# A change to a kernel

A Trainium2 kernel in raw Bass. Each change is traced through the code before it is run; then its result is given, and at the end why.

## The inputs

The reference program's inputs, by name, type and shape:

~~~text
L0_attn_x: float32 [16, 256, 128]
L0_attn_W_theta: float32 [32, 128]
L0_attn_W_phi: float32 [32, 128]
L0_attn_W_g: float32 [128, 128]
L0_ffn_w1_w: float32 [512, 128]
L0_ffn_w1_s: float32 [512]
L0_ffn_w2_w: float32 [512, 128]
L0_ffn_w2_s: float32 [512]
L0_ffn_h1_w: float32 [512, 512]
L0_ffn_h1_s: float32 [512]
L0_ffn_h2_w: float32 [512, 512]
L0_ffn_h2_s: float32 [512]
L0_ffn_w3_w: float32 [128, 512]
L0_ffn_w3_s: float32 [128]
L1_attn_W_Q: float32 [128, 128]
L1_attn_W_K: float32 [128, 128]
L1_attn_W_V: float32 [128, 128]
L1_attn_W_O: float32 [128, 128]
L1_ffn_Wr: float32 [8, 128]
L1_ffn_A: float32 [8, 64, 128]
L1_ffn_Bw: float32 [8, 128, 64]
~~~

## The kernel

This version passes the check below. Parts that the changes do not touch are left out, as marked.

~~~python
from contextlib import ExitStack
from dataclasses import dataclass, field
import numpy as np
import concourse.bass as bass
from concourse import mybir
F32 = mybir.dt.float32
F32R = mybir.dt.float32r
BF16 = mybir.dt.bfloat16
ALU = mybir.AluOpType
ACT = mybir.ActivationFunctionType
AX = mybir.AxisListType.X
NB = 16
S = 256
D = 128
HID = 512
NC = 8
TC = 512
NH = 16
DHEAD = 8
EPS = 1e-5
NEG = -1.0e30
SCALE = float(1.0 / np.sqrt(np.float32(DHEAD)))
PARTS = [(0, 1024), (1024, 2048), (2048, 3072), (3072, 4352), (4352, 5632)]
NEEDED = (1, 3, 5)
@dataclass
class Step:
    name: str
    n: int
    c: int = 0
    j: int = 0
    h: int = 0
    u: int = 0
    g: int = 0
    s: int = 0
    kind: str = ""
    b: int = 0
    b2: int = 0
    i: int = 0
    x: int = 0
    emptied: list = field(default_factory=list)
    emptied2: list = field(default_factory=list)
    given: object = None
    src: object = None
    at: dict = field(default_factory=dict)
    done: float = 0.0
TAKES = {
    "cast_v": [("V", 0.85, 0.95)], "cast_a": [("A", 1.1, 1.2)], "low": [("V", 1.3, 1.4)], "scan": [("A", 1.1, 1.2)],
    "second_parts": [("V", 0.4, 0.5)], "flag": [("P", 0.2, 0.3), ("V", 0.1, 0.15)], "mark": [("P", 0.1, 0.1)],
    "masks": [("G", 2.5, 2.5)],
    "stat": [("V", 1.19, 1.28)], "power": [("G", 1.34, 1.38)], "scaled": [("V", 0.07, 0.15)],
    "norm": [("V", 0.51, 0.6), ("G", 1.54, 1.57)], "norm_v": [("V", 0.75, 0.83)], "norm_a": [("A", 1.54, 1.65)],
    "xtf": [("P", 0.36, 0.6), ("A", 0.48, 0.59), ("V", 0.6, 0.69)], "xta": [("P", 0.36, 0.6), ("A", 0.48, 0.59)],
    "xtp": [("P", 0.36, 0.6), ("A", 0.48, 0.59)],
    "up_first": [("P", 2.7, 2.85)], "up": [("P", 0.92, 1.07)], "silu": [("A", 0.57, 0.68)], "mul": [("V", 0.66, 0.75)],
    "split": [("A", 0.49, 0.6), ("V", 0.6, 0.69)], "hid": [("P", 0.92, 1.07)], "gelu": [("A", 0.69, 0.66)],
    "down": [("P", 0.92, 1.07)], "y": [("A", 0.57, 0.67)], "back": [("P", 0.37, 0.6), ("V", 0.6, 0.68)],
    "fuse": [("P", 0.25, 0.35), ("A", 0.2, 0.3)], "gram": [("P", 0.99, 1.06), ("A", 0.26, 0.36)],
    "half": [("P", 0.5, 0.57), ("A", 0.26, 0.36)], "fold": [("P", 0.5, 0.57), ("A", 0.26, 0.36)],
    "att0": [("P", 1.08, 1.15), ("V", 0.6, 0.68)],
    "table": [("P", 1.1, 1.3), ("V", 0.6, 0.68)], "logit": [("P", 0.37, 0.55), ("V", 0.85, 0.95)],
    "tanh": [("A", 0.09, 0.2)], "gate": [("V", 0.14, 0.23)], "pick": [("G", 2.75, 2.82)], "pick_b": [("G", 1.25, 1.3)],
    "expert": [("P", 0.42, 0.6), ("V", 0.33, 0.41)],
    "qk": [("P", 0.95, 1.02), ("V", 1.9, 2.05)], "turned": [("G", 1.23, 1.27)],
    "cast0": [("A", 0.52, 0.62), ("S", 0.95, 0.95), ("D", 2.5)], "rest0": [("G", 1.11, 1.16)],
    "cast1": [("A", 0.52, 0.62), ("S", 0.95, 0.95), ("D", 2.5)],
    "rest1": [("G", 1.12, 1.16), ("S", 0.95, 0.95), ("D", 2.3)], "reloc": [("S", 2.95, 2.95), ("D", 5.0)],
    "value": [("P", 0.83, 1.05), ("A", 0.48, 0.59)], "vexp": [("A", 0.31, 0.41)], "ones": [("S", 2.4, 2.4), ("D", 6.0)],
    "pass1": [("P", 0.29, 0.46), ("V", 0.868, 0.95)], "peak": [("V", 0.14, 0.22), ("A", 0.13, 0.24), ("G", 0.2, 0.26)],
    "max_out": [("P", 0.22, 0.29), ("V", 0.2, 0.27), ("S", 1.18, 1.18), ("D", 3.8)],
    "pass2": [("P", 0.17, 0.34), ("A", 0.69, 0.81), ("G", 0.59, 0.63)],
    "weigh": [("P", 0.69, 0.78)], "weighed": [("P", 0.69, 0.78), ("A", 0.27, 0.38)],
    "upright": [("P", 0.45, 0.6), ("V", 0.65, 0.73)],
    "flat": [("P", 0.27, 0.44), ("A", 0.27, 0.38)], "proj": [("P", 0.64, 0.71), ("V", 0.33, 0.41)], "store": [("S", 0.9, 0.9)],
    "half_stat": [("V", 0.85, 1.0)], "half_power": [("G", 0.8, 0.8)], "half_norm": [("V", 0.5, 0.6)],
    "half_xt": [("P", 0.3, 0.44), ("A", 0.27, 0.38)], "half_expert": [("P", 0.45, 0.71), ("V", 0.33, 0.42)],
    "half_store": [("S", 0.9, 0.9)],
    "lone": [("P", 0.25, 0.4), ("A", 0.15, 0.2)], "lone_x": [("P", 0.4, 0.55), ("A", 0.15, 0.2)],
    "lone_m": [("P", 0.2, 0.35), ("V", 0.1, 0.16)], "lone_g": [("P", 0.5, 0.6), ("V", 1.0, 1.1)],
    "lone_power": [("G", 0.7, 0.7)], "lone_df": [("V", 0.07, 0.15)],
}
HOPS = {"P": 0.06, "V": 0.04, "A": 0.04, "G": 0.08, "S": 0.05}
COMES = {"stat": [3.5], "cast_v": [5.6, 12.6], "cast_a": [7.1, 8.5, 10.6]}
BESIDE = ("norm",)
TILES = {"pass1": "h", "pass2": "h", "weigh": "q", "weighed": "q", "max_out": "q"}
TABLES = {"silu": "silu", "gelu": "gelu", "pass2": "exp"}
AHEAD = 0.0
STAY = 0.0
WEIGH = 5.9
KEPT = 5
SLOTS = 8
QUEUED = 1.0
LEAD = 20
LONE = 4.0
FILLED = 0.65
QUEUE = [(0, 0), (0, 1), (0, 2), (0, 3), (0, 4), (1, 0), (0, 5), (0, 6), (0, 7),
         (1, 1), (1, 2), (1, 3), (1, 4), (1, 5), (1, 6), (1, 7)]
class Ring:
    def __init__(self, ids):
        self.ids, self.i = list(ids), -1
        self.free = {k: [] for k in self.ids}
    def get(self, order):
        while True:
            for k in range(len(self.ids)):
                i = self.ids[(self.i + 1 + k) % len(self.ids)]
                free = self.free[i]
                if free is not None and order.left(free) <= order.clock["P"] + AHEAD:
                    self.i = self.ids.index(i)
                    self.free[i] = None
                    return i, free
            yield
class Banks:
    def __init__(self, free):
        self.free, self.ids = free, [6, 7]
    def get(self, order):
        while True:
            for i in self.ids:
                free = self.free[i]
                if free is not None and order.left(free) <= order.clock["P"] + AHEAD:
                    self.free[i] = None
                    return i, free
            yield
class Order:
    def __init__(self):
        self.steps, self.count = [], {}
        self.clock = dict.fromkeys("PVAGS", 0.0)
        self.lnr = Ring(range(3))
        self.xtr = Ring(range(2))
        self.bank = [[] for _ in range(8)]
        self.sr = Banks(self.bank)
        self.gr = Ring(range(3))
        self.l0r = Ring(range(1))
        self.moer = Ring(range(2))
        self.xpr = Ring(range(2))
        self.rope = Ring(range(1))
        self.yr = Ring(range(1))
        self.jobs = []
        self.l0_done = set()
        self.queue = list(QUEUE)
        self.ups = 0
        self.opened = False
        self.last_down = {}
        self.dead = []
        self.first = None
        self.turn = {"prep": 0, "reloc": 0, "peaks": 0, "probs": 0, "weigh": 0}
        self.qfree = [None] * KEPT
        self.vfree = [None] * KEPT
        self.otfree = [[], []]
        self.vqfree = [[], []]
        self.vcfree = [[], []]
        self.hmfree = []
        self.pbfree = [[] for _ in range(SLOTS)]
        self.outs = [0] * NC
        self.added, self.picked = set(), {}
        self.into = [0, 0]
# ... lines 155 to 158 left out
    def put(self, name, **k):
        n = self.count.get(name, 0)
        self.count[name] = n + 1
        if name in ("up", "hid", "down"):
            self.into[k["s"]] += 1
            self.lasts = k["s"]
        elif name == "xtf":
            self.into[k["s"]] = 0
        st = Step(name, n, **k)
        self.steps.append(st)
        src = list(st.src) if isinstance(st.src, (list, tuple)) else [st.src]
        if name in ("hid", "down"):
            src = src[st.x:st.x + 2]
        ready = max([s.at["A"] if s.name in ("cast0", "cast1") else s.done for s in src if s is not None]
                    + [self.left(st.emptied)])
        later = self.left(st.emptied2)
        if n < len(COMES.get(name, ())):
            ready = max(ready, COMES[name][n])
        t = ready
        late = name + "_late" if self.dead and name + "_late" in TAKES else name
        if name == "up" and not self.opened:
            late = "up_first"
        for i, (eng, us, *way) in enumerate(TAKES[late]):
            if eng == "D":
                t += us
                continue
            if eng == "P":
                kind = TILES.get(name, "f")
                self.clock["P"] += 0.094 * (kind != self.pe)
                self.pe = kind
            if eng == "A":
                table = "gelu" if name == "tanh" and self.table == "silu" else TABLES.get(name, self.table)
                self.clock["A"] += 1.29 * (table != self.table)
                self.table = table
            if i or name == "up":
                t = max(t, later - 0.45 * (name == "up"))
            s0 = max((ready if name in BESIDE else t) + HOPS[eng], self.clock[eng])
            if eng == "P":
                self.fill(s0)
                self.idle_from = s0 + us
            self.note(eng, s0, s0 + us, name)
            self.clock[eng] = s0 + us
            t = st.at[eng] = s0 + way[0]
        st.done = max([t] + [st.at[e] for e in st.at if name in BESIDE])
        return st
    def fill(self, t):
        free = {b: f for b, f in enumerate(self.bank) if f}
        if not free or not self.opened:
            return
        each = 0.06 if self.count.get("masks") else 0.23
        b = min(free, key=lambda b: self.left(free[b]))
        n = int((t - max(self.idle_from, self.left(free[b]) + 0.06) - 0.15) * FILLED / each)
        if n > 1:
            self.note("P", max(self.idle_from, self.left(free[b]) + 0.06), max(self.idle_from, self.left(free[b]) + 0.06) + each * n, "keep")
            k = self.count.get("keep", 0)
            self.count["keep"] = k + 1
            self.steps.insert(-1, Step("keep", k, x=n, b=b, kind="w" if each > 0.1 else "", emptied=free[b]))
    def note(self, eng, a, z, name):
        pass
    def left(self, steps):
        return max([s.at["A"] if s.name == "pass2" else s.at["V"] - 0.25 if s.name == "logit" else s.done
                    for s in steps or []] + [0.0])
    def add(self, prio, job, tiles="f"):
        self.jobs.append((prio, len(self.steps), job, tiles))
    def run(self):
        while self.jobs:
            n = len(self.steps)
            self.jobs.sort(key=lambda j: ((j[0]() if callable(j[0]) else j[0]) - STAY * (j[3] == self.pe), j[1]))
            for j in list(self.jobs):
                if next(j[2], "end") == "end":
                    self.jobs.remove(j)
                if len(self.steps) > n:
                    break
            else:
                self.clock["P"] += 0.1
                assert self.clock["P"] < 1e4, "no job can go on"
    def until(self, t):
        while self.clock["P"] + AHEAD < t:
            yield
    def single(self):
        while True:
            ok = [b for b in range(6) if self.bank[b] is not None and self.left(self.bank[b]) <= self.clock["P"] + AHEAD]
            if ok:
                b = min(ok, key=lambda b: self.left(self.bank[b]))
                free, self.bank[b] = self.bank[b], None
                return b, free
            yield
    def pair(self, eng):
        while True:
            for b in (4, 2, 0):
                if self.clock[eng] < self.clock["P"] + QUEUED and self.bank[b] is not None and self.bank[b + 1] is not None and self.left(self.bank[b] + self.bank[b + 1]) <= self.clock["P"] + AHEAD:
                    return b
            yield
    def layer_norm(self, kind, c, src):
        i, free = yield from self.lnr.get(self)
        st = self.put("stat", kind=kind, c=c, i=i, emptied=free, src=src)
        yield from self.until(st.done - 0.5)
        st = self.put("power", kind=kind, c=c, i=i, src=st)
        yield from self.until(st.done - 0.3)
        if kind == "n":
            st = self.put("scaled", c=c, i=i, src=st)
        nm = self.put("norm_a" if kind == "n" else "norm", kind=kind, c=c, i=i, src=st)
        yield from self.until(nm.done)
        return i, nm
# ... lines 263 to 285 left out
    def feed(self, s, box):
        p, c = box["ffn"]
        while not self.opened:
            yield
        while p and c not in self.l0_done:
            yield
        i, nm = yield from self.layer_norm("f", c, None)
        b, free = yield from self.sr.get(self)
        xt = self.put("xtf", c=c, s=s, i=i, b=b, emptied=free, src=nm)
        self.lnr.free[i] = [xt]
        self.sr.free[b] = [xt]
        box["xt"] = xt
    def next_feed(self, s):
        if not self.queue:
            return None
        box = {"ffn": self.queue.pop(0)}
        self.add(1, self.begin(box) if box["ffn"] == QUEUE[0] else self.feed(s, box))
        return box
    def rank(self, s):
        return 3 - 0.01 * self.into[s]
    def stream(self, s):
        box = self.next_feed(s)
        while box:
            p, c = box["ffn"]
            first = (p, c) == QUEUE[0]
            while "xt" not in box:
                yield
            xt = box["xt"]
# ... lines 314 to 328 left out
            for j in range(4):
# ... lines 330 to 338 left out
                self.bank[b], self.bank[b2] = [si], [h]
                if last is not None:
                    parts.append(self.put("split", c=c, j=j - 1, s=s, g=0, i=last.i, src=last))
                    self.gr.free[last.i] = [parts[-1]]
# ... lines 343 to 375 left out
            self.add(2.85, self.ending(p, c, b, mm))
        if self.first is None:
            self.first = s
        self.dead.append(mm)
    def ending(self, p, c, b, mm):
        _, free = yield from self.yr.get(self)
        y = self.put("y", c=c, b=b, src=mm, emptied=free)
        self.bank[b] = [y]
        yield from self.until(y.done)
        b, free = yield from self.sr.get(self)
        bk = self.put("back", c=c, b=b, emptied=free, src=y)
        self.sr.free[b] = [bk]
        self.yr.free[0] = [bk]
        self.add(2, self.first_moe(c, bk) if p else self.attn0(c, bk))
    def normed_T(self, kind, c, src):
        yield from self.until(src.done - 0.5)
        i, nm = yield from self.layer_norm(kind, c, src)
        x, xfree = yield from self.xtr.get(self)
        b, free = yield from self.sr.get(self)
        xt = self.put("xta", c=c, i=i, x=x, b=b, emptied=free, emptied2=xfree, src=nm)
        self.lnr.free[i] = [xt]
        self.sr.free[b] = [xt]
        yield from self.until(xt.done)
        return x, xt
# ... lines 400 to 426 left out
    def moe(self, c, src, kind):
# ... lines 428 to 435 left out
        gt = self.put("gate", c=c, i=n, src=gt)
        while kind == "n" and c >= NC - 3 and self.turn["probs"] < NB:
            yield
        wb = self.put("pick", c=c, i=n, src=gt, given=lg)
# ... lines 440 to 449 left out
    def first_moe(self, c, src):
        o = yield from self.moe(c, src, "m")
        yield from self.prepare(c, o)
    def prepare(self, c, src):
        sr = self.sr
        while self.turn["prep"] != c:
            yield
        yield from self.until(src.done - 0.5)
# ... lines 458 to 466 left out
        for side in (1, 0):
            if a is not None:
                yield from self.until(a.at["G"] - 1.0)
            b, free = yield from sr.get(self)
# ... lines 471 to 478 left out
                a = self.put(rest, c=c, g=side, src=a)
        self.rope.free[0] = []
        b, free = yield from sr.get(self)
        va = self.put("value", c=c, x=x, b=b, emptied=free)
        sr.free[b] = [va]
        self.xpr.free[x] = [va]
        for h in range(2):
            self.add(2.5, self.attend(2 * c + h, a, va))
        if c >= NC - 2:
            self.add(LONE, self.lone(c, x, xt))
    def lone(self, c, x, xt):
        while len(self.dead) < 2:
            yield
        sr, i, mm = self.sr, c - NC + 4, xt
        for name in ("lone", "lone_x", "lone_m", "lone_g"):
            yield from self.until(mm.done)
            b, free = yield from sr.get(self)
            mm = self.put(name, c=c, x=x, i=i, b=b, emptied=free, src=mm)
            sr.free[b] = [mm]
            if name == "lone_x":
                self.added.add(c)
        lg = mm
        for name in ("lone_power", "lone_df", "tanh", "gate"):
            yield from self.until(mm.done - 0.3)
            mm = self.put(name, c=c, i=i, src=mm)
        while self.turn["probs"] < 2 * c - 4:
            yield
        self.picked[c] = [self.put("pick", c=c, i=i, src=mm, given=lg), self.put("pick_b", c=c, i=i, src=mm)]
    def opening(self):
        for n in range(KEPT):
            m = 1 if n < 3 else 2
            while len(self.dead) < m:
                yield
            yield from self.until(self.dead[m - 1].done)
            if m == 2:
                self.sr.ids = [6, 7, 5, 4]
            self.qfree[n] = [self.dead[m - 1]]
            self.vfree[n] = [self.put("ones", i=n, x=m, src=self.dead[m - 1])]
    def attend(self, u, prep, va):
        while self.turn["reloc"] != u or self.qfree[u % KEPT] is None:
            yield
        yield from self.until(max(self.left(self.qfree[u % KEPT]), prep.done - 0.5))
        rl = self.put("reloc", u=u, c=u // 2, emptied=self.qfree[u % KEPT], src=prep)
        self.qfree[u % KEPT] = None
        self.turn["reloc"] += 1
        self.add(self.lead, self.peaks(u, rl), "h")
        while self.vfree[u % KEPT] is None:
            yield
        yield from self.until(self.left(self.vfree[u % KEPT]))
        self.put("vexp", u=u, src=va, emptied=self.vfree[u % KEPT])
        self.vfree[u % KEPT] = None
    def lead(self):
        return 5.5 if self.count.get("pass1", 0) < self.count.get("pass2", 0) + LEAD else 6.5
    def peaks(self, u, rl):
        while self.turn["peaks"] != u:
            yield
        yield from self.until(rl.done)
        for i in range(8):
            k = yield from self.pair("V")
            p1 = self.put("pass1", u=u, g=i, src=rl, b=k, emptied=self.bank[k] + self.bank[k + 1])
            self.bank[k] = self.bank[k + 1] = [p1]
            yield
        self.turn["peaks"] += 1
        self.add(5.2, self.maxima(u, p1))
    def maxima(self, u, p1):
        yield from self.until(p1.done - 0.3)
        pk = self.put("peak", u=u, src=p1, emptied=self.hmfree)
        yield from self.until(pk.done)
        b, free = yield from self.sr.get(self)
        mx = self.put("max_out", u=u, b=b, emptied=free, src=pk)
        self.hmfree = [mx]
        self.sr.free[b] = [mx]
        yield from self.until(mx.done)
        self.add(6, self.probs(u, mx), "h")
    def probs(self, u, mx):
        while self.turn["probs"] != u or len(self.dead) < 2:
            yield
        ps = []
        self.add(WEIGH, self.weigher(u, ps), "q")
        for i in range(8):
            while self.pbfree[i % SLOTS] is None:
                yield
            k = yield from self.pair("A")
            p2 = self.put("pass2", u=u, g=i, b=k, src=mx, emptied=self.bank[k] + self.bank[k + 1],
                          emptied2=self.pbfree[i % SLOTS])
            self.pbfree[i % SLOTS] = None
            self.bank[k] = self.bank[k + 1] = [p2]
            ps.append(p2)
            if i < 7:
                yield
        self.qfree[u % KEPT] = [p2]
        self.turn["probs"] += 1
        if u == NB - 1:
            self.sr.ids = [6, 7, 5, 4, 3, 2, 1, 0]
    def weigher(self, u, ps):
        while self.turn["weigh"] != u:
            yield
        for g in range(4):
            while len(ps) < 2 * g + 2:
                yield
            yield from self.until(ps[2 * g + 1].done)
            if g % 2 == 0:
                while self.otfree[u % 2] is None:
                    yield
                b, free = yield from self.sr.get(self)
                w = self.put("weigh", u=u, g=g, b=b, emptied=free)
            else:
                w = self.put("weighed", u=u, g=g, b=b, emptied2=self.otfree[u % 2], src=w)
                self.otfree[u % 2] = [] if g < 3 else None
                self.sr.free[b] = [w]
            self.pbfree[2 * g % SLOTS] = self.pbfree[(2 * g + 1) % SLOTS] = [w]
            if g < 3:
                yield
        self.turn["weigh"] += 1
        self.vfree[u % KEPT] = [w]
        self.add(6.6, self.fin(u, w))
    def fin(self, u, w):
        yield from self.until(w.done)
        while self.vqfree[u % 2] is None:
            yield
        vqfree, self.vqfree[u % 2] = self.vqfree[u % 2], None
        b, free = yield from self.sr.get(self)
        o = self.put("upright", u=u, b=b, emptied=free, emptied2=vqfree, src=w)
        self.sr.free[b] = [o]
        self.otfree[u % 2] = [o]
        while self.vcfree[u % 2] is None:
            yield
        yield from self.until(o.done)
        b, free = yield from self.sr.get(self)
        on = self.put("flat", u=u, b=b, emptied=free, emptied2=self.vcfree[u % 2], src=o)
        self.vqfree[u % 2] = self.sr.free[b] = [on]
        self.vcfree[u % 2] = None
        yield from self.until(on.done)
        while u // 2 >= NC - 2 and u // 2 not in self.added:
            yield
        b, free = yield from self.sr.get(self)
# ... lines 615 to 626 left out
    def half_moe(self, u, src):
# ... lines 628 to 640 left out
        yield from self.until(xt.done)
        while c not in self.picked:
            yield
        pk = self.picked[c][u % 2]
# ... lines 645 to 649 left out
    def lay(self):
        self.add(lambda: self.rank(0), self.stream(0))
        self.add(lambda: self.rank(1), self.stream(1))
        self.add(4, self.opening())
        self.run()
class Once:
    def __init__(self, e, seen=None):
        self.e, self.seen = e, dict(seen or {})
    def wait_ge(self, sem, n):
        if n > 0 and self.seen.get(id(sem), 0) < n:
            self.e.wait_ge(sem, n)
            self.seen[id(sem)] = n
def build(nc, I, out):
    order = Order()
    with ExitStack() as ctx:
        def sb(name, shape, dt=F32):
            return ctx.enter_context(nc.sbuf_tensor(name, shape, dt))
        def sem(name):
            return ctx.enter_context(nc.semaphore(name))
        X = sb("X", [128, 32, D])
        IDN = sb("IDN", [128, 128])
        IDB = sb("IDB", [128, 128], BF16)
        IM = sb("IM", [128, 2, 128], BF16)
        MK = sb("MK", [128, 2, 2, 128], BF16)
        SC = sb("SC", [128, 17])
        TH = sb("TH", [32, 2, 128])
        PG = sb("PG", [128, 128])
        WR = sb("WR", [128, 8])
        WQ = sb("WQ", [128, 3, 128])
        WO = sb("WO", [128, 128])
        COS = sb("COS", [128, S])
        SIN = sb("SIN", [128, S])
        MHALF = sb("MHALF", [128, 4])
        ST = sb("ST", [128, 3, 4, 6])
        MV = sb("MV", [128, 3, 4, 2])
        VE = sb("VE", [128, 3, 4])
        RS = sb("RS", [128, 3, 4])
        NR = sb("NR", [128, 3, 4])
        XN = sb("XN", [128, 3, 4, 128])
        XT = sb("XT", [128, 2, TC])
        TOP = sb("TOP", [128, 4, 2, 8])
        WHO = sb("WHO", [128, 4, 2, 8], mybir.dt.uint32)
        BOTH = sb("BOTH", [1, 4, 2, 2], mybir.dt.uint32)
        DF = sb("DF", [128, 4, 2])
        TT = sb("TT", [128, 4, 2])
        GS = sb("GS", [128, 4, 2, 2])
        PT = sb("PT", [128, 8, 128])
        WT = sb("WT", [128, 2, 128])
        WB = sb("WB", [128, 2, 2, 128])
        MEAN = sb("MEAN", [128, 1])
        LV, LX, LC, LE, LR = (sb(n, [128, 2, 2]) for n in ("LV", "LX", "LC", "LE", "LR"))
        FL = sb("FL", [128, 5])
        FS = sb("FS", [128, 6])
        FI = sb("FI", [1, 1], mybir.dt.int32)
        Y = sb("Y", [128, TC])
        AT = sb("AT", [128, 128])
        CG = sb("CG", [128, 2, 128])
        T1 = sb("T1", [128, 2, 128])
        T2 = sb("T2", [128, 2, 128])
        XP = sb("XP", [128, 2, TC])
        AE = XT[:, 0, :].rearrange("p (k d) -> p k d", k=4)
        BT = XT[:, 1, :].rearrange("p (k d) -> p k d", k=4)
        MASKS = XP[:, 0, :].rearrange("p (k d) -> p k d", k=4)
        RA = sb("RA", [128, 2, TC])
        MX = sb("MX", [128, 2, 4, NH])
        PK = sb("PK", [128, 2, 2, NH])
        HM = sb("HM", [128, 2, 2, NH], BF16)
        MT = sb("MT", [32, 2, S], BF16)
        def staged(stack, name, shape, dt=F32):
            return stack.enter_context(nc.sbuf_tensor(name, shape, dt))
        early = ExitStack()
        W5 = staged(early, "W5", [128, 5632])
        early.close()
        VS = sb("VS", [128, 32, 128])
        CB = sb("CB", [128, 2, 3, TC], BF16)
        first = ExitStack()
        XH, XL, PH_, PL_ = {}, {}, {}, {}
        for s in (order.first, 1 - order.first):
            XH[s] = staged(first, f"XH{s}", [128, TC], F32R)
            XL[s] = staged(first, f"XL{s}", [128, TC], F32R)
            for k in "ab":
                PH_[s, k] = staged(first, f"{k}h{s}", [128, 4 * TC], F32R)
                PL_[s, k] = staged(first, f"{k}l{s}", [128, 4 * TC], F32R)
        G = staged(first, "G", [128, 3, TC])
        WH = staged(first, "WH", [128, 5632], F32R)
        WL = staged(first, "WL", [128, 5632], F32R)
        first.close()
        QS, KS, VA = {}, {}, {}
        for n in range(KEPT):
            QS[n] = sb(f"QS{n}", [128, 8, S], BF16)
            KS[n] = sb(f"KS{n}", [128, 8, S], BF16)
            VA[n] = sb(f"VA{n}", [128, 2, NH, 32])
        PB = sb("PB", [128, SLOTS, 3, 2, 128])
        OT = [sb(f"OT{n}", [128, 2, S]) for n in range(2)]
        VC = sb("VC", [128, 2, S])
        VQ = sb("VQ", [128, 2, 2, 128])
        RC = sb("RC", [128, 2 * NH])
        WBL = sb("WBL", [128, 2, 2, 128])
        PSA = ctx.enter_context(nc.psum_tensor("PSA", [128, 8, 512], F32))
        DQ = nc.dram_tensor("dq", [NB, 6, 2, 8, 8, S], BF16)
        DKK = nc.dram_tensor("dk", [NB, 6, 2, 8, 8, S], BF16)
        s_w = [sem(f"s_w{i}") for i in range(5)]
        s_id, s_sc, s_rest = sem("s_id"), sem("s_sc"), sem("s_rest")
        s_x = [sem(f"s_x{i}") for i in range(NC)]
        s_dk = [[sem(f"s_dq{c}"), sem(f"s_dk{c}")] for c in range(2)]
        s_one = [sem(f"s_one{u}") for u in range(KEPT)]
        s_far = [sem(f"s_far{u}") for u in range(KEPT)]
        s_qs = [sem(f"s_qs{u}") for u in range(KEPT)]
        s_m = [sem(f"s_m{u}") for u in range(KEPT)]
        v_first = sem("v_first")
        a_hm, g_hm = sem("a_hm"), sem("g_hm")
        g_ve = sem("g_ve")
        s_out, p_up_right, p_flat, v_vq, a_vc = (sem(n) for n in ("s_out", "p_up_right", "p_flat", "v_vq", "a_vc"))
        p_xtf, p_up, p_hid, p_down, p_back = (sem(n) for n in ("p_xtf", "p_up", "p_hid", "p_down", "p_back"))
        p_xta, p_fuse, p_gram, p_half, p_fold, p_att0 = (
            sem(n) for n in ("p_xta", "p_fuse", "p_gram", "p_half", "p_fold", "p_att0"))
        p_logit, p_table, p_expert, p_xtp, p_qk = (sem(n) for n in ("p_logit", "p_table", "p_expert", "p_xtp", "p_qk"))
        p_value, p_max, p_pass1, p_pass2, p_weigh = (
            sem(n) for n in ("p_value", "p_max", "p_pass1", "p_pass2", "p_weigh"))
        p_proj, p_flag = sem("p_proj"), sem("p_flag")
        p_half_xt, p_half_expert, a_half_xt = (sem(n) for n in ("p_half_xt", "p_half_expert", "a_half_xt"))
        v_half_stat, v_half_ve, v_half_xn = (sem(n) for n in ("v_half_stat", "v_half_ve", "v_half_xn"))
        g_half_rs = sem("g_half_rs")
        p_lone, a_lone, p_lone_x, a_lone_x, p_lone_m, v_lone = (
            sem(n) for n in ("p_lone", "a_lone", "p_lone_x", "a_lone_x", "p_lone_m", "v_lone"))
        p_lone_g, v_lone_top, v_lone_who, v_lone_both, v_lone_df, g_lone, v_lone_scaled = (
            sem(n) for n in ("p_lone_g", "v_lone_top", "v_lone_who", "v_lone_both", "v_lone_df", "g_lone", "v_lone_scaled"))
        a_xh, a_silu, a_gelu, a_hi, a_y, a_wh = (sem(n) for n in ("a_xh", "a_silu", "a_gelu", "a_hi", "a_y", "a_wh"))
        a_xn, a_xt, a_fuse, a_gram, a_half, a_fold, a_tanh = (
            sem(n) for n in ("a_xn", "a_xt", "a_fuse", "a_gram", "a_half", "a_fold", "a_tanh"))
        a_xp, a_value, a_vexp, a_prob, a_ot, a_scan, a_cast = (
            sem(n) for n in ("a_xp", "a_value", "a_vexp", "a_prob", "a_ot", "a_scan", "a_cast"))
        v_stat, v_nr, v_xn, v_xl, v_h, v_lo, v_x = (
            sem(n) for n in ("v_stat", "v_nr", "v_xn", "v_xl", "v_h", "v_lo", "v_x"))
        v_wh, v_wl, v_sec, v_flag = (sem(n) for n in ("v_wh", "v_wl", "v_sec", "v_flag"))
        v_top, v_who, v_both, v_df, v_gs, v_table = (sem(n) for n in ("v_top", "v_who", "v_both", "v_df", "v_gs", "v_table"))
        v_turn, v_mx, v_peak, v_mt, v_rc = (sem(n) for n in ("v_turn", "v_mx", "v_peak", "v_mt", "v_rc"))
        g_c, g_rs, g_xn, g_wb, g_turn, g_rest, g_sel = (
            sem(n) for n in ("g_c", "g_rs", "g_xn", "g_wb", "g_turn", "g_rest", "g_sel"))
        xin = I["x"].rearrange("b (c p) d -> p (b c) d", p=128)
        xout = out.rearrange("b (c p) d -> p (b c) d", p=128)
        n_w4 = 10 * 16
        n_dk = 6 * 16
        def bank(i):
            return PSA[:, i, :]
        def chunk(c):
            return X[:, 4 * c:4 * c + 4, :].rearrange("p a d -> p (a d)")
        def summed(i, h):
            return WB[:, i, h, :] if i < 2 else WBL[:, i - 2, h, :]
        def cut(t, k):
            return t[:, TC * k:TC * k + TC]
        nth_down, k = {}, 0
        for st in order.steps:
            if st.name == "down" and st.x:
                k += 1
                nth_down[id(st)] = k
        x_age, ages, nth_x, k = {}, {}, {}, 0
        for st in order.steps:
            ages[id(st)] = x_age.get(st.c, 0)
            if st.name in ("back", "att0", "expert", "proj", "half_expert"):
                k += 1
                x_age[st.c] = nth_x[id(st)] = k
        def emptied(w, steps):
            for st in steps:
# ... lines 814 to 867 left out
                elif st.name == "upright":
                    w.wait_ge(v_vq, m)
                elif st.name == "flat":
                    w.wait_ge(a_vc, m)
                else:
                    assert False, st.name
        def wh_done(w, part):
            w.wait_ge(v_wh, 1 + (part > 3))
            w.wait_ge(a_wh, min(part, 3))
        def ffns_dead(w, n):
            for st in order.dead[:n]:
                w.wait_ge(p_down, nth_down[id(st)])
        def tensor(e, w, steps, lo):
            def term(o, col, hi, low, part, first, last):
                e.matmul(o, WH[:, col:col + 128], hi, start=first, stop=False)
                if lo:
                    w.wait_ge(v_wl, NEEDED[part])
                    e.matmul(o, WL[:, col:col + 128], hi, start=False, stop=False)
                return e.matmul(o, WH[:, col:col + 128], low, start=False, stop=last)
            for st in steps:
# ... lines 888 to 909 left out
                elif st.name == "hid":
                    H, L = PH_[st.s, "ab"[g]], PL_[st.s, "ab"[g]]
# ... lines 912 to 919 left out
                elif st.name == "down":
                    H, L = PH_[st.s, "a"], PL_[st.s, "a"]
# ... lines 922 to 942 left out
                elif st.name == "gram":
# ... lines 944 to 946 left out
                    for h in range(2):
                        for j in range(2):
                            R = XN[:, st.i, 2 * h + j, :]
# ... lines 950 to 973 left out
                elif st.name == "logit":
# ... lines 975 to 977 left out
                    for h in range(2):
                        t = e.matmul(PSA[:, b, 8 * h:8 * h + 8],
                                     XT[:, st.x, 256 * h:256 * h + 1].to_broadcast([128, 128]), WR[:, :],
                                     start=True, stop=True)
                    t.then_inc(p_logit, 1)
# ... lines 983 to 1010 left out
                elif st.name == "lone_m":
                    w.wait_ge(a_lone_x, st.src.n + 1)
                    w.wait_ge(g_c, 6)
                    emptied(w, st.emptied)
                    e.matmul(PSA[:, b, 0:2], MEAN[:, 0:1].to_broadcast([128, 128]), LX[:, st.i - 2, :], start=True,
                             stop=True).then_inc(p_lone_m, 1)
                elif st.name == "lone_g":
                    w.wait_ge(v_lone, st.src.n + 1)
                    emptied(w, st.emptied)
                    for h in range(2):
                        C = LC[:, st.i - 2, h:h + 1]
                        e.matmul(PSA[:, b, 16 * h:16 * h + 8], C.to_broadcast([128, 128]), WR[:, :], start=True, stop=True)
                        t = e.matmul(PSA[:, b, 16 * h + 8:16 * h + 9], C.to_broadcast([128, 128]), C, start=True, stop=True)
                    t.then_inc(p_lone_g, 1)
                elif st.name == "table":
                    w.wait_ge(s_rest, n_w4)
                    emptied(w, st.emptied)
                    for k in range(4):
                        R = slice(64 * st.x, 64 * st.x + 64)
# ... lines 1030 to 1050 left out
                elif st.name == "pass1":
                    K, Q = KS[u % KEPT], QS[u % KEPT]
# ... lines 1053 to 1068 left out
                elif st.name == "keep":
# ... lines 1070 to 1073 left out
                    for _ in range(st.x):
                        ID = IDN if early else IDB
                        e.matmul(PSA[:, b, 0:128], ID[:, :], ID[:, :], start=True, stop=True)
                elif st.name == "max_out":
                    w.wait_ge(g_hm, st.src.n + 1)
                    emptied(w, st.emptied)
                    T = PSA[0:32, b, 0:128].bitcast(BF16)
# ... lines 1081 to 1084 left out
                elif st.name == "pass2":
                    K, Q = KS[u % KEPT], QS[u % KEPT]
# ... lines 1087 to 1096 left out
                elif st.name in ("weigh", "weighed"):
# ... lines 1098 to 1101 left out
                    for k in range(2):
                        for v in range(4):
                            P = PB[:, (2 * g + v // 2) % SLOTS, :, v % 2, :]
# ... lines 1105 to 1116 left out
                elif st.name == "flat":
                    w.wait_ge(v_vq, st.src.n + 1)
                    emptied(w, st.emptied)
                    for h in range(2):
# ... lines 1121 to 1129 left out
        def vector(e, w):
            for st in order.steps:
# ... lines 1132 to 1209 left out
                elif st.name == "table":
                    w.wait_ge(p_table, n + 1)
                    e.tensor_tensor(PT[:, st.x::2, :], PSA[:, b, :].rearrange("p (k d) -> p k d", k=4),
                                    IDN[:, :].rearrange("p (o d) -> p o d", o=1).to_broadcast([128, 4, 128]),
                                    ALU.add).then_inc(v_table, 1)
                elif st.name == "logit":
# ... lines 1216 to 1237 left out
                    w.wait_ge(v_half_stat, 2 * n + 1)
                    for j in range(2):
                        t = e.bn_aggr(MV[:, i, j, :], ST[:, i, j, :])
                    t.then_inc(v_half_stat, 1)
                    w.wait_ge(v_half_stat, 2 * n + 2)
                    e.tensor_scalar(VE[:, i, 0:2], MV[:, i, 0:2, 1], EPS, None, ALU.add).then_inc(v_half_ve, 1)
                elif st.name == "half_norm":
                    w.wait_ge(g_half_rs, n + 1)
                    for j in range(2):
                        t = e.tensor_scalar(XN[:, i, j, :], X[:, 2 * u + j, :], MV[:, i, j, 0:1], RS[:, i, j:j + 1],
                                            ALU.subtract, ALU.mult)
                    t.then_inc(v_half_xn, 1)
                elif st.name == "lone_m":
                    w.wait_ge(p_lone_m, n + 1)
                    w.wait_ge(a_lone_x, st.src.n + 1)
                    e.tensor_tensor(LC[:, i - 2, :], LX[:, i - 2, :], PSA[:, b, 0:2], ALU.subtract).then_inc(v_lone, 1)
                elif st.name == "lone_g":
                    w.wait_ge(p_lone_g, n + 1)
                    for h in range(2):
                        e.max(TOP[:, i, h, :], PSA[:, b, 16 * h:16 * h + 8]).then_inc(v_lone_top, 1)
                    e.tensor_scalar(LE[:, i - 2, :], PSA[:, b, 8:25:16], 1.0 / 128, EPS, ALU.mult, ALU.add).then_inc(
                        v_lone_df, 1)
                    for h in range(2):
                        w.wait_ge(v_lone_top, 2 * n + h + 1)
                        e.max_index(WHO[:, i, h, :], TOP[:, i, h, :], PSA[:, b, 16 * h:16 * h + 8]).then_inc(v_lone_who, 1)
                    w.wait_ge(v_lone_who, 2 * n + 2)
                    e.tensor_copy(BOTH[:, i, :, :], WHO[0:1, i, :, 0:2]).then_inc(v_lone_both, 1)
                    e.tensor_tensor(DF[:, i, :], TOP[:, i, :, 0], TOP[:, i, :, 1], ALU.subtract).then_inc(v_lone_df, 1)
                elif st.name == "lone_df":
                    w.wait_ge(g_lone, st.src.n + 1)
                    w.wait_ge(v_lone_df, 2 * n + 2)
                    e.tensor_tensor(DF[:, i, :], DF[:, i, :], LR[:, i - 2, :], ALU.mult).then_inc(v_lone_scaled, 1)
                elif st.name == "half_expert":
                    w.wait_ge(p_half_expert, n + 1)
                    w.wait_ge(v_x, ages[id(st)])
                    half = X[:, 2 * u:2 * u + 2, :].rearrange("p a d -> p (a d)")
                    e.tensor_tensor(half, PSA[:, b, 0:256], half, ALU.add).then_inc(v_x, 1)
                elif st.name == "qk":
                    w.wait_ge(p_qk, n + 1)
                    w.wait_ge(s_rest, n_w4)
                    w.wait_ge(g_rest, 2 * n)
                    for k, T in enumerate((COS, SIN)):
                        T = T[:, :].rearrange("p (o s) -> p o s", o=1).to_broadcast([128, 2, S])
                        e.tensor_tensor(RA[:, k, :].rearrange("p (h s) -> p h s", h=2),
                                        bank(b).rearrange("p (h s) -> p h s", h=2), T, ALU.mult).then_inc(v_turn, 1)
                    w.wait_ge(v_turn, 3 * n + 2)
                    e.stream_shuffle(RA[:, 1, :], RA[:, 1, :], [r ^ 8 for r in range(32)]).then_inc(v_turn, 1)
                elif st.name == "pass1":
                    w.wait_ge(p_pass1, n + 1)
                    e.tensor_reduce(MX[:, u % 2, 1:4, :].rearrange("p t (l g) -> p l t g", l=2)[:, :, :, g],
                                    PSA[:, b:b + 2, 0:384].rearrange("p l (t k) -> p l t k", t=3), AX,
                                    ALU.max).then_inc(v_mx, 1)
                elif st.name == "peak":
                    w.wait_ge(v_mx, st.src.n + 1)
                    w.wait_ge(g_c, 3)
                    w.wait_ge(g_hm, n - 1)
                    e.tensor_reduce(PK[:, u % 2, :, :], MX[:, u % 2, :, :].rearrange("p (q k) h -> p q h k", k=2), AX,
                                    ALU.max).then_inc(v_peak, 1)
                elif st.name == "max_out":
                    w.wait_ge(p_max, n + 1)
                    if u >= 2:
                        w.wait_ge(s_m[(u - 2) % KEPT], 32 * ((u - 2) // KEPT + 1))
                    e.tensor_copy(MT[:, u % 2, :], PSA[0:32, b, 0:128].bitcast(BF16)).then_inc(v_mt, 1)
                elif st.name == "upright":
                    O = bank(b).rearrange("p (m r) -> p m r", r=16)
                    w.wait_ge(p_up_right, n + 1)
                    e.reciprocal(RC[:, :], O[:, :, 8]).then_inc(v_rc, 1)
                    w.wait_ge(v_rc, n + 1)
                    for s in st.emptied2:
                        w.wait_ge(p_flat, s.n + 1)
                    e.tensor_tensor(VQ[:, u % 2, :, :].rearrange("p t (m r) -> p (t m) r", r=8), O[:, :, 0:8],
                                    RC[:, :].rearrange("p (m o) -> p m o", o=1).to_broadcast([128, 2 * NH, 8]),
                                    ALU.mult).then_inc(v_vq, 1)
        def scalar(e, w):
            for st in order.steps:
                n, c, b, i, u, g = st.n, st.c, st.b, st.i, st.u, st.g
                if st.name == "norm_a":
                    w.wait_ge(v_nr, st.src.n + 1)
                    for j in range(4):
                        t = e.activation(XN[:, i, j, :], X[:, 4 * c + j, :], ACT.Identity, bias=NR[:, i, j:j + 1],
                                         scale=RS[:, i, j:j + 1])
                    t.then_inc(a_xn, 1)
                elif st.name == "xtf":
                    w.wait_ge(p_xtf, n + 1)
                    e.activation(XH[st.s][:, :], bank(b), ACT.Copy).then_inc(a_xh, 1)
                elif st.name == "silu":
                    w.wait_ge(p_up, 2 * n + 1)
                    w.wait_ge(s_sc, 16)
                    for s in st.emptied:
                        w.wait_ge(v_lo, s.n + 1)
                    e.activation(G[:, i, :], bank(b), ACT.Silu, scale=SC[:, st.j:st.j + 1]).then_inc(a_silu, 1)
                elif st.name == "gelu":
                    w.wait_ge(p_hid, n + 1)
                    k = 8 + 4 * g + st.j
                    e.activation(bank(b), bank(b), ACT.Gelu, scale=SC[:, k:k + 1]).then_inc(a_gelu, 1)
                elif st.name == "split":
                    dst = "aba"[g]
                    if g == 0:
                        w.wait_ge(v_h, st.src.n + 1)
                    else:
                        w.wait_ge(a_gelu, st.src.n + 1)
                    e.activation(cut(PH_[st.s, dst], st.j), G[:, i, :] if g == 0 else bank(b), ACT.Copy).then_inc(a_hi, 1)
                elif st.name == "y":
                    w.wait_ge(p_down, nth_down[id(st.src)])
                    w.wait_ge(p_back, n)
                    e.activation(Y[:, :], bank(b), ACT.Copy, scale=SC[:, 16:17]).then_inc(a_y, 1)
                elif st.name == "cast_a":
                    a, z = PARTS[st.j]
                    w.wait_ge(s_w[st.j], 16)
                    e.activation(WH[:, a:z], W5[:, a:z], ACT.Copy).then_inc(a_wh, 1)
                elif st.name == "scan":
                    a, z = PARTS[st.j]
                    w.wait_ge(v_wl, st.j + 1)
                    e.activation(W5[:, a:z], WL[:, a:z].bitcast(F32), ACT.Abs,
                                 accum_out=FL[:, st.j:st.j + 1]).then_inc(a_scan, 1)
                elif st.name == "xta":
                    w.wait_ge(p_xta, n + 1)
                    w.wait_ge(p_table, 2)
                    for s in st.emptied2:
                        w.wait_ge({"att0": p_att0, "expert": p_expert, "half_expert": p_half_expert}[s.name], s.n + 1)
                    e.activation(XT[:, st.x, :], bank(b), ACT.Copy).then_inc(a_xt, 1)
                elif st.name == "half_xt":
                    w.wait_ge(p_half_xt, n + 1)
                    for s in st.emptied2:
                        w.wait_ge({"expert": p_expert, "half_expert": p_half_expert}[s.name], s.n + 1)
                    e.activation(XT[:, st.x, 0:256], PSA[:, b, 0:256], ACT.Copy).then_inc(a_half_xt, 1)
                elif st.name == "lone":
                    w.wait_ge(p_lone, n + 1)
                    e.activation(LV[:, i - 2, :], PSA[:, b, 0:2], ACT.Copy).then_inc(a_lone, 1)
                elif st.name == "lone_x":
                    w.wait_ge(p_lone_x, n + 1)
                    e.activation(LX[:, i - 2, :], PSA[:, b, 0:2], ACT.Copy).then_inc(a_lone_x, 1)
                elif st.name == "fuse":
                    w.wait_ge(p_fuse, n + 1)
                    e.activation(AT[:, :], PSA[:, b, 0:128], ACT.Copy, scale=float(1.0 / np.sqrt(128.0))).then_inc(
                        a_fuse, 1)
                elif st.name == "gram":
                    w.wait_ge(p_gram, n + 1)
# ... lines 1376 to 1442 left out
        def gpsimd(e, w):
# ... lines 1444 to 1447 left out
            for st in order.steps:
# ... lines 1449 to 1481 left out
                elif st.name in ("pick", "pick_b"):
# ... lines 1483 to 1493 left out
                    for k, to in enumerate((summed(i, h), WT[:, h, :])):
                        t = e.tensor_tensor(to, PT[:, bass.ds(who[2 * h + k], 1), :].rearrange("p o d -> p (o d)"),
                                            GS[:, i, h, k:k + 1].to_broadcast([128, 128]), ALU.mult)
                    t.then_inc(g_wb, 1)
                    w.wait_ge(g_wb, 4 * n + 2 * h + 1)
# ... lines 1499 to 1508 left out
                elif st.name == "pass2":
                    P = PB[:, n % SLOTS, 0:2, :, :].rearrange("p t l q -> p (t l) q")
# ... lines 1511 to 1513 left out
        def sync(e, w):
# ... lines 1515 to 1529 left out
            def spread(st, part):
                for h in range(2):
                    to = (DQ, DKK)[st.g][2 * st.c + h, places[st.g][part]].rearrange("t l w g s -> (l w g) t s")
                    m = to.shape[1]
                    e.dma_start(to, CB[:, st.g, part, S * h:S * h + S].rearrange("p (o s) -> p o s", o=1).to_broadcast(
                        [128, m, S])).then_inc(s_dk[st.c % 2][st.g], 16)
            for st in order.steps:
# ... lines 1537 to 1579 left out
        def _(e):
            sync(e, Once(e))
        @block.tensor
        def _(e):
            w = Once(e)
            tensor(e, w, order.steps[:split], True)
            w.wait_ge(v_flag, 1)
            some = e.value_load(FI[0:1, 0:1], min_val=0, max_val=128)
            with e.If(some < 1):
                tensor(e, Once(e, w.seen), order.steps[split:], False)
            with e.Else():
                tensor(e, Once(e, w.seen), order.steps[split:], True)
        @block.vector
        def _(e):
            vector(e, Once(e))
        @block.scalar
        def _(e):
            scalar(e, Once(e))
        @block.gpsimd
        def _(e):
            gpsimd(e, Once(e))
def kernel(**inputs):
# ... lines 1602 to 1604 left out
    T = lambda a: np.ascontiguousarray(a.T)
    def rows(a):
        return np.ascontiguousarray(a.reshape(-1, 128, a.shape[1]).transpose(1, 0, 2).reshape(128, -1))
# ... lines 1608 to 1635 left out
    half = (np.tile(far.reshape(6, S), (1, 8)).view(np.uint32) + 0x8000 >> 16).astype(np.uint16)
# ... lines 1637 to 1644 left out
    I = {k: nc.dram_tensor(f"in_{k}", v.shape, mybir.dt.from_np(v.dtype), kind="ExternalInput").ap()
         for k, v in arrays.items()}
    out = nc.dram_tensor("out_0", (NB, S, D), F32, kind="ExternalOutput").ap()
# ... lines 1648 to 1651 left out
~~~

## The check

Each version is built for the chip and then run in the instruction-level simulator with its race detector on. The run must end, and the outputs must be finite and agree with the reference within bounds. A version can fail by a data race, a semaphore race, a deadlock, NaN or inf, wrong values, a read of memory that it has not written, or a refusal by the build. The simulator fills memory that was never written with NaN and refuses most reads of bytes that still belong to an earlier tile.

## Change 1, to the kernel above

~~~diff
--- before.py
+++ after.py
@@ -85,7 +85,7 @@
 TABLES = {"silu": "silu", "gelu": "gelu", "pass2": "exp"}
 AHEAD = 0.0
 STAY = 0.0
-WEIGH = 5.9
+WEIGH = 6.5
 KEPT = 5
 SLOTS = 8
 QUEUED = 1.0
~~~

### Trace

1. The diff has one hunk. `WEIGH = 5.9` becomes `WEIGH = 6.5`. The constant is used once, in `self.add(WEIGH, self.weigher(u, ps), "q")`. It names no buffer, bank or semaphore; it is a job priority, so it can alter the order in which `weigh` and `weighed` steps are laid down among `pass1`, `pass2`, `max_out`, `upright` and the rest. Touched through that order: `PB` slots, `OT`, `VA`, PSUM banks, and the counts of every semaphore that goes by step number.

2. How does the priority act? `run` sorts `self.jobs` by priority and then age, and tries each with `next` until one lays a step. Lower numbers go first. Before: `weigher` at 5.9 stood ahead of `probs` at 6 and of `peaks` when `lead()` gives 6.5, and behind `peaks` at 5.5. After: 6.5 stands behind `probs` at 6, ties with the late `peaks` at 6.5 (the second key decides), and ahead of `fin` at 6.6. So `pass2` steps run ahead of the weighing where banks allow.

3. Can `probs` overrun the `PB` slots? Eight slots, `SLOTS = 8`. For u=0, trips i=0..7 each pass `while self.pbfree[i % SLOTS] is None: yield`, lay `pass2`, and set that entry to None. For u=1, i=0, slot 0 is None until the weigher at g=0 runs `self.pbfree[2 * g % SLOTS] = self.pbfree[(2 * g + 1) % SLOTS] = [w]`. Thus `probs` yields with nothing laid, and the sort falls to the weigher. The new `pass2` carries `emptied2=[w]`, so its writer has the proper step to wait on. The fourth pair, g=3, frees slots 6 and 7 alike. The overrun is closed by the None guard.

4. Is there a planner deadlock? With `probs` blocked on a slot, `weigher` needs `len(ps) >= 2*g+2`, which holds for earlier pairs; then `until` waits on clock P, which `run` advances by 0.1 when no job can go on. The weigher needs `otfree[u % 2]` and an `sr` bank. `otfree` returns in `fin` after `upright`; `fin` at 6.6 is lower than 6.5 but the loop tries every job in the list, so a blocked weigher does not block it. A weigher of u+1 waits on `turn["weigh"]`, advanced by the previous weigher. No cycle follows.

5. Does `weigh` hold an `sr` bank across trips while others wait? At even g `sr.get` sets the bank to None, and `weighed` at odd g returns it. Between them the weigher needs `ps[2*g+1]`, which needs `pass2` banks from `pair` and free slots. Take g=1: slots 2 and 3 of u were either free or held by u-1, whose weigher finished before this one began. So those `pass2` steps can proceed. They need a pair from 4, 2, 0; in the main phase `sr.ids` is [6, 7, 5, 4], and pairs 2 and 0 stay outside it. At the end `sr.ids` widens to all eight only after the last `pass2` has been laid: `turn["probs"] += 1` precedes it. `fin` can occupy at most one bank at a time and frees it as it lays the step. Closed.

6. Is a new `u` of `pass2` able to overwrite q/k/v buffers? `qfree[u % KEPT] = [p2]` is set after the eighth `pass2`, and reads of QS and KS by `pass1` of that u precede it through `max_out`. `vfree[u % KEPT] = [w]` is set after the fourth pair, so `vexp` of u+5 waits on the weighing itself, not on `probs`. Later weighing means later `vexp`, never earlier. `attend` blocks the `vexp` of u+5 until then.

7. Is the semaphore numbering sensitive? `put` gives `n` in order of laying, and both weighers and probs stay in u order by `turn`. In `gpsimd`, `PB[:, n % SLOTS, ...]` uses the pass2 count, 8u+i, giving slot i; `tensor` reads `(2 * g + v // 2) % SLOTS`, slots 2g and 2g+1. These agree whatever the interleaving.

8. Could a cross-engine order cycle arise? Every engine walks the same `order.steps`, and a step refers to earlier laid steps through `src` or `emptied`. Two waits by hidden counts, as in `v_half_stat`, use per-name `n`. `peak` waits `g_hm >= n - 1`, and `max_out` waits `s_m[(u - 2) % KEPT]`, 32 per use; that increment is issued by DMA on `sync`, partly left out. `peaks` can shift relative to weighing, but `MX[:, u % 2]` reuse is paced by `turn["peaks"]` and the `peak` steps, neither of which includes weighing.

9. That pacing deserves a test: could `pass1` of u+2 overwrite `MX[u%2]` before `peak` of u? `maxima` stands at 5.2, ahead of `peaks` at either lead, and both `pass1` reduction and first `peak` reduction run on VectorE in order. A weighing moved behind does not favour `peaks` over `maxima`. The hidden body of `emptied` and the `weighed` copy into `OT` are left out, so their waits rest on the step lists above.

10. PSUM: the Trainium skill says bank access by two engines must be ordered per bank and quadrant. Each step's `emptied` names the bank's last user, and the same bookkeeping covers any order laid.

11. The riskiest access is `pass2` of u+1 writing `PB` slot i while the u weighing reads it, closed by `self.pbfree[i % SLOTS] is None` and `emptied2`. Order and speed change, dependences do not; a pass is forecast, with small residual risk in hidden waits that may rest on the old order.

Verdict before the run: it passes the check (chance of passing: 88 in 100).

### Result

The version failed with a data race.

~~~text
RaceCondition: Single-core race (core 0)
WRITE(HM) without proper synchronization with prior op READ(HM) which is Pool instruction #369, but this WRITE is only synchronized with Pool instructions through #360.
Prior Instruction I-17312 :  PL TensorTensor wait:S[a_hm]>=10 out=[dt.bfloat16@HM_set+16:[[64, 128], [32, 2], [1, 16]]] in=[dt.float32@PK_set+32:[[64, 128], [1, 32]], dt.bfloat16@HM_set:[[64, 128], [32, 2], [1, 16]]] op=AluOpType.add  update:S[g_hm]++1
Current Instruction I-15714 : ACT Activation wait:S[v_peak]>=11 out=[dt.bfloat16@HM_set:[[64, 128], [32, 2], [1, 16]]] in=[dt.float32@PK_set:[[64, 128], [1, 32]], 0, -1, 0] func=ActivationFunctionType.Copy  update:S[a_hm]++1
~~~

## Trying a fix

The message sets the `peak` write of `HM` on ACT, which waits `v_peak` >= 11 (u=10), against the Pool read that waits `a_hm` >= 10 (u=9); they touch one `HM`. `maxima` lays `peak` with `emptied=self.hmfree`, but never claims it; `hmfree` changes only after `sr.get` and `max_out`. `WEIGH = 6.5` lets `peaks` pass the weigher, which likely delays that bank. So `peak` 10 is laid before `max_out` 9 and inherits `max_out` 8 as its guard; `max_out` 9 would also read overwritten `HM`. The repair has to claim `hmfree` until `max_out`. A held `maxima` could then let `pass1` of u+2 overwrite `MX[:, u % 2]` before `peak` u, the reuse step 9 took as safe, so `peaks` must wait for `max_out` of u-2 too. A wait on ACT alone would leave the laid order unsound.

~~~diff
--- before.py
+++ after.py
@@ -531,5 +531,5 @@
         return 5.5 if self.count.get("pass1", 0) < self.count.get("pass2", 0) + LEAD else 6.5
     def peaks(self, u, rl):
-        while self.turn["peaks"] != u:
+        while self.turn["peaks"] != u or self.count.get("max_out", 0) < u - 1:
             yield
         yield from self.until(rl.done)
@@ -543,5 +543,8 @@
     def maxima(self, u, p1):
         yield from self.until(p1.done - 0.3)
-        pk = self.put("peak", u=u, src=p1, emptied=self.hmfree)
+        while self.hmfree is None:
+            yield
+        hmfree, self.hmfree = self.hmfree, None
+        pk = self.put("peak", u=u, src=p1, emptied=hmfree)
         yield from self.until(pk.done)
         b, free = yield from self.sr.get(self)
~~~

`peak` 10 can be laid only after `max_out` 9, which it then carries as `emptied`; that matrix step waits for the Pool read through `g_hm`. The count guard keeps `MX` intact and holds no bank, and `max_out` never needs later `peaks`, so no planner cycle arises. The new risk is another order-dependent wait in left-out lines, exposed by the later weighing. The single-buffer fault itself is closed, so a pass is more likely than not. Chance of passing: 84 in 100.

The patched version failed with a data race.

~~~text
RaceCondition: Single-core race (core 0)
WRITE(RC) without proper synchronization with prior op READ(RC) which is DVE instruction #1121, but this WRITE is only synchronized with DVE instructions through #1120.
Prior Instruction I-14238 : DVE TensorTensor wait:S[p_flat]>=9 out=[dt.float32@VQ_set:[[512, 128], [1, 256]]] in=[dt.float32@PSA_set+3072:[[4096, 128], [16, 32], [1, 8]], dt.float32@RC_set:[[32, 128], [1, 32], [0, 8]]] op=AluOpType.mult  update:S[v_vq]++1
Current Instruction I-14240 : DVE Reciprocal wait:S[p_up_right]>=12 out=[dt.float32@RC_set:[[32, 128], [1, 32]]] in=[dt.float32@PSA_set+2568:[[4096, 128], [16, 32]]]  update:S[v_rc]++1
~~~

### A second try, on top of the first

The run shows no `HM` race now: the first fault is gone, and another shows. The prior operation is the `tensor_tensor` of one `upright`, which reads `RC` and raises `v_vq`. The current one is the `reciprocal` of the `upright` with n=11, which writes the single `RC` after only `p_up_right` >= 12. The wait on `v_rc` covers the earlier write, not the multiply's read, and VectorE order is not accepted as completion. Likely other steps between two `upright` steps used to carry that completion; `WEIGH = 6.5` lays weighing and `fin` closer together. Since each `upright` raises `v_vq` once, the `reciprocal` has to wait for `v_vq` >= n. That closes reuse under any laid order. `VQ` keeps its own `p_flat` wait, and `MX` reuse is paced through `max_out`.

~~~diff
--- before.py
+++ after.py
@@ -1305,4 +1305,5 @@
                     O = bank(b).rearrange("p (m r) -> p m r", r=16)
                     w.wait_ge(p_up_right, n + 1)
+                    w.wait_ge(v_vq, n)
                     e.reciprocal(RC[:, :], O[:, :, 8]).then_inc(v_rc, 1)
                     w.wait_ge(v_rc, n + 1)
~~~

Before the write with n=11 the engine now waits for eleven increments of `v_vq`, so the preceding multiply has finished reading `RC`. That multiply stands earlier in the same program, so the wait cannot form a cycle, and n=0 asks for nothing. Counts and space are unchanged. The residual risk is a further reuse in left-out lines, such as `OT` or `VC`, that rested on the former order and was hidden by this stop. Chance of passing: 80 in 100.

The patched version passed the check.

The pass confirms the two cures together on `HM` and `RC`; the patched version was not run on a chip. `WEIGH = 6.5` stays. The need for the `max_out` test in `peaks` is not proven. The first cure also rests on left-out lines: the ACT branch of `peak` is not printed. What delayed the bank and what formerly covered `RC` were guesses at an order not printed.

## Why change 1 failed

The engines run in parallel, and unsynchronized access to the same memory is a real hazard, as the Trainium skill's overview page has it. A list of a buffer's last users that is refreshed only after a yield can therefore hand the next writer a stale user, unless it is marked taken when the writer is laid. Before the change only the laid order, each `max_out` ahead of the next `peak`, protected `HM`. A chip could overwrite `HM` before Pool or TensorE has read it.

`RC` falls under a second rule, which the second message applies: between two compute instructions of VectorE, as here, a later write has to be synchronized with the earlier read, and a place in the program is not enough. That is what the race detector asks; no run shows a chip giving wrong values through `RC`. The `v_rc` wait orders the multiply after its own `reciprocal`; no printed wait ordered the next `reciprocal` after that multiply. Up to then the order of other steps likely supplied that wait indirectly.

The trace in hindsight. Step 11 went wrong: "Order and speed change, dependences do not". Step 10's "the same bookkeeping covers any order laid" was said of PSUM banks, where the printed `get` and `pair` code does hold a taken bank back; step 11 widened it to every buffer. No step visited `HM` or `hmfree`, and step 1 omitted them.

Step 9 came nearest but asked only about `MX`. It relied on `maxima` at 5.2 standing ahead of `peaks`. Priority does not help a generator that yields: `turn["peaks"]` advances and adds `maxima` without any test that the previous unit's `max_out` is laid. Step 8's claim that the `peak` steps also pace `MX` reuse had no such test in `peaks` behind it either; the patched version adds one, and no fault in `MX` was reported.

Steps 3 and 6 showed the contrast: `pbfree`, `qfree` and `vfree` are set to None when taken, and `hmfree` was not. That comparison exposes the first hole before any run.

No step visited `RC` either. It is one buffer for all units, while `VQ` beside it is indexed by `u % 2` and has its own wait. Asking what orders the next `reciprocal` after the last read of `RC` would have exposed the second hole, which the first had hidden.

To carry over. When a change only reorders a planner's jobs, check for every reused buffer with a free-list that the list is marked taken when the writer is laid, or updated before any yield; a list refreshed only after a yield can hand the next writer a stale user. For a buffer with no such list, find the wait, or the chain of waits, that orders its next write after its last read, on the same engine too.
